# A change to a kernel

A Trainium2 kernel in raw Bass. Each change is traced through the code before it is run; then its result is given, and at the end why.

## The inputs

From the reference program:

~~~python
kernel_name = 'mk_cond_seq_d2_seqx_r2_f1f0e5'
~~~

The reference program's inputs, by name, type and shape:

~~~text
x: float32 [4, 1024, 576]
cond_1152: float32 [4, 576]
L0_cond_W_qkv: float32 [576, 1728]
L0_cond_b_qkv: float32 [1728]
L0_cond_W_proj: float32 [576, 576]
L0_cond_b_proj: float32 [576]
L0_cond_W_fc1: float32 [576, 2304]
L0_cond_b_fc1: float32 [2304]
L0_cond_W_fc2: float32 [2304, 576]
L0_cond_b_fc2: float32 [576]
L0_cond_W_ada: float32 [576, 3456]
L0_cond_b_ada: float32 [3456]
L1_cond_P: float32 [576, 64]
L1_cond_W: float32 [2016, 576]
L1_cond_b: float32 [2016]
~~~

## The kernel

This version passes the check below. Parts that the changes do not touch are left out, as marked.

~~~python
from contextlib import ExitStack
import concourse.bass as bass
from concourse import mybir
F32 = mybir.dt.float32
F32R = mybir.dt.float32r
ALU = mybir.AluOpType
ACT = mybir.ActivationFunctionType
AX = mybir.AxisListType
P = 128
B, L, C = 4, 1024, 576
H = 16
D = C // H
NHEAD = B * H
FF = 4 * C
R = 64
# ... lines 16 to 18 left out
FULL = C // P
REM = C - FULL * P
CPAD = (FULL + 1) * P
GT = 512
SUB = GT // P
HALF = C // 2
START = 1
SQUARINGS = 16
SHIFT_MSA, SCALE_MSA, GATE_MSA, SHIFT_MLP, SCALE_MLP, GATE_MLP, GB_FC2 = range(7)
MOD = (SHIFT_MSA, SCALE_MSA, SHIFT_MLP, SCALE_MLP)
A_TILES = 2 * (FULL + 1)
# ... lines 30 to 32 left out
def raw(ap):
    return ap.bitcast(F32)
def load_split_weight(eng, dst, src, cols, sem):
    for s in range(2):
        eng.dma_start(raw(dst[:, s * FULL:(s + 1) * FULL, :]),
                      src[s, 0:FULL * P, cols].rearrange("(k p) n -> p k n", p=P)).then_inc(sem, 16)
        eng.dma_start(raw(dst[s * REM:(s + 1) * REM, 2 * FULL, :]), src[s, FULL * P:C, cols]).then_inc(sem, 16)
# ... lines 40 to 57 left out
def set_start(eng, sems):
    for s in sems:
        eng.sem_inc(s, START)
def c_slot(half, c):
    return (half * (FULL + 1) + c) % 2
# ... lines 63 to 65 left out
def chain_state(nc, ctx):
    sb = lambda n, s: ctx.enter_context(nc.sbuf_tensor("x_" + n, s, F32))
    return {"m": sb("m", [R, 2 * R]),
            "row": sb("row", [R, 2 * R]),
            "qt": sb("qt", [R, C]),
            "neg": sb("neg", [R, R]),
            "ex": sb("ex", [R, B, 2, R])}
def make_identity(nc, pool, ident, zeroed, made):
    pool.memset(ident[:], 0.0).then_inc(zeroed, 1)
    pool.wait_ge(zeroed, 1)
    pool.affine_select(out=ident[:], in_=ident[:], compare_op=ALU.not_equal, fill=1.0, base=0,
                       pattern=[[-1, P]], channel_multiplier=1).then_inc(made, 1)
def stage_qkv(nc, x, b_qkv, wqkv, mod, q_s, k_s, v_s, weights, state, u_s, rot_s):
# ... lines 79 to 84 stand in the diff
    plan = [(s, d, share, i) for (s, d), share in zip(flat, shares) for i in range(share)]
    assert len(plan) == QKM and all(s.shape[1] == share * 2 * B * BLK for s, _, share, _ in plan)
    with ExitStack() as ctx:
        sb = lambda n, s, d=F32: ctx.enter_context(nc.sbuf_tensor("q_" + n, s, d))
        ps = lambda n, s: ctx.enter_context(nc.psum_tensor("q_psum_" + n, s, F32))
        sem = stage_semaphores(nc, ctx, "q_", reused=True)
        passed = sem("passed")
        w = sb("w", [P, W_TILES, 3 * C], F32R)
        bqk = sb("bqk", [P, QKM])
        bv = sb("bv", [P, C])
        ident = sb("ident", [P, P])
        xt = sb("xt", [P, 2, SUB, C])
        xn = sb("xn", [P, 2, SUB, CPAD])
        md = sb("md", [P, 2, len(MOD) * (FULL + 1)])
# ... lines 99 to 103 left out
        ht = sb("ht", [P, 2, A_TILES, GT], F32R)
        hf = sb("hf", [P, FULL + 1, GT])
        qko = sb("qko", [P, QR, 2, GT], F32R)
        vf = sb("vf", [P, VR, C])
        vo = sb("vo", [P, VR, 2, C], F32R)
        pt = ps("pt", [P, 2, GT])
        pqk = ps("pqk", [P, 3, 512])
# ... lines 111 to 113 left out
        m, row, qt, neg, ex = (state[x] for x in ("m", "row", "qt", "neg", "ex"))
        ones = sb("ones", [R, R])
        zs = sb("zs", [R, R])
        sq = sb("sq", [R, R])
        col = sb("col", [R, 8])
        ut = sb("ut", [R, C])
        us = sb("us", [P, FULL + 1, 2 * R], F32R)
        ro = sb("ro", [R, 2, 2, C], F32R)
        p_x = ps("x", [R, 512])
        p_ee = p_x[:, 2 * R:2 * R + 6 * R].rearrange("p (s n) -> p s n", s=2)[:, :, 0:R]
        p_u = pt[:, 0, 0:(FULL + 1) * R].rearrange("p (k n) -> p k n", n=R)
        halves = ((0, HALF), (HALF, C))
        rows = lambda k: P if k < FULL else REM
        XL = 7
# ... lines 128 to 131 left out
        x_ready, x_link, ones_made = sem("x_ready"), sem("x_link"), sem("ones_made")
        tail, u_turned, us_hi, us_lo = sem("tail"), sem("u_turned"), sem("us_hi"), sem("us_lo")
        ro_ready, ro_hi, ro_lo = sem("ro_ready"), sem("ro_hi"), sem("ro_lo")
        ro_out, u_out = [sem(f"ro_out{i}") for i in range(2)], sem("u_out")
        w_in, zeroed, ident_made = sem("w_in"), sem("zeroed"), sem("ident_made")
        x_in = [sem(f"x_in{i}") for i in range(2)]
        md_in = [sem(f"md_in{i}") for i in range(2)]
        dve_link, var_ready, std_ready, rstd_ready, xn_ready = (
            sem("dve_link"), sem("var_ready"), sem("std_ready"), sem("rstd_ready"), sem("xn_ready"))
        t_ready, hi_ready, full_ready, lo_ready = (
            sem("t_ready"), sem("hi_ready"), sem("full_ready"), sem("lo_ready"))
        qk_ready, qk_hi = sem("qk_ready"), sem("qk_hi")
        qk_lo = [sem(f"qk_lo{i}") for i in range(QR)]
        qk_out = [sem(f"qk_out{i}") for i in range(QR)]
        v_ready, v_hi = sem("v_ready"), sem("v_hi")
        v_full = [sem(f"v_full{i}") for i in range(2)]
        v_lo = [sem(f"v_lo{i}") for i in range(VR)]
        v_out = [sem(f"v_out{i}") for i in range(VR)]
        NK = FULL + 1
        def groups(eng, body):
            with eng.Fori(0, B - 1) as b:
                body(b, 0, False)
                body(b, 1, False)
            body(B - 1, 0, True)
            body(B - 1, 1, True)
# ... lines 157 to 162 stand in the diff
            return QKM * b + (QKM * half + m) // 2
        with nc.Block() as block:
            @block.sync
            def _(sp):
                def load(b, half):
                    sp.dma_start(xt[:, half], x[bass.ds(b * L + half * GT, GT), :]
                                 .rearrange("(t p) c -> p t c", p=P)).then_inc(x_in[half], 16)
                    sp.dma_start(md[:, half], mod[bass.ds(b, 1)].rearrange("a p n -> (a p) n")) \
                      .then_inc(md_in[half], 16)
                load(0, 0)
                load(0, 1)
                load_split_weight(sp, w, wqkv, slice(0, 3 * C), w_in)
                sp.dma_start(bqk[:], b_qkv[0:2 * C].rearrange("(m p) -> p m", p=P),
# ... lines 176 to 184 left out
                def body(b, half, last):
                    g = 2 * b + half
                    if not last:
                        wait_alone(sp, xn_ready, g + 1, passed)
                        sp.wait_ge(lo_ready, NK * (g + 1))
                        load(b + 1, half)
                    for m in range(QKM):
                        sp.wait_ge(qk_lo[m % QR], START + (QKM // QR) * g + m // QR + 1)
                        for name, r0, r1 in (("q", 0, C), ("k", C, 2 * C)):
                            a, z = max(r0, m * P), min(r1, (m + 1) * P)
                            if a < z:
                                dst = q_s if name == "q" else k_s
                                sp.dma_start(
                                    dst[:, bass.ds(b * C + a - r0, z - a), half * GT:(half + 1) * GT]
                                    .rearrange("s f t -> f s t"),
                                    raw(qko[a - m * P:z - m * P, m % QR])).then_inc(qk_out[m % QR], 16)
                        _, dst, share, i = plan[m]
                        sp.wait_ge(w_lo, QKM * g + m + 1)
                        sp.dma_start(dst[:, :, bass.ds((share * g + i) * BLK, BLK)], raw(ws[:, block_slot(half, m)])) \
                          .then_inc(ws_out[block_slot(half, m)], 16)
                        if m + 2 < QKM:
                            load_block(g, half, m + 2)
                        elif not (last and half == 1):
                            load_block(g + 1, 1 - half, m + 2 - QKM)
                    for t in range(SUB):
                        wait_alone(sp, v_lo[t % VR], START + (SUB // VR) * g + t // VR + 1, passed)
                        for s in range(2):
                            sp.dma_start(
                                v_s[s, half * GT + t * P:half * GT + (t + 1) * P, bass.ds(b * C, C)],
                                raw(vo[:, t % VR, s])) \
                              .then_inc(v_out[t % VR], 16)
                groups(nc.sync, body)
                sp.wait_ge(us_lo, 3)
                sp.dma_start(u_s, raw(us[:])).then_inc(u_out, 16)
                for b in range(B):
                    sp.wait_ge(ro_lo, 2 * (b + 1))
                    sp.dma_start(rot_s[b].rearrange("s r c -> r s c"), raw(ro[:, b % 2])).then_inc(ro_out[b % 2], 16)
                sp.wait_ge(u_out, 16)
                for i in range(2):
                    sp.wait_ge(ro_out[i], 16 * B // 2)
                for i in range(2):
                    sp.wait_ge(ws_out[i], START + 16 * QKM * B)
                for m in range(QR):
                    sp.wait_ge(qk_out[m], START + 16 * out_count(m, 2 * B))
                for t in range(VR):
                    sp.wait_ge(v_out[t], START + 32 * (SUB // VR) * 2 * B)
            @block.gpsimd
            def _(pool):
                make_identity(nc, pool, ident, zeroed, ident_made)
                pool.memset(ones[:], 1.0).then_inc(ones_made, 1)
                def normalise(g, half):
                    if not (isinstance(g, int) and g < 2):
                        pool.wait_ge(t_ready, NK * (g - 1))
                    wait_alone(pool, rstd_ready, g + 1, passed)
                    for t in range(SUB):
                        for a, z, o in ((0, C, 0), (FULL * P, C, C)):
                            i = pool.tensor_scalar(xn[:, half, t, o:o + z - a], xt[:, half, t, a:z],
                                                   rstd[:, half, t:t + 1], shift[:, half, t:t + 1],
                                                   ALU.mult, ALU.add)
                    i.then_inc(xn_ready, 1)
                def lows(g, half):
                    for c in range(NK):
                        pool.wait_ge(hi_ready, NK * g + c + 1)
                        pool.wait_ge(full_ready, NK * g + c + 1)
                        pool.tensor_tensor(ht[:, half, NK + c, :], hf[:, c, :], raw(ht[:, half, c, :]), ALU.subtract) \
                            .then_inc(lo_ready, 1)
# ... lines 251 to 253 left out
                def body(b, half, last):
# ... lines 255 to 259 left out
                    for t in range(SUB):
                        pool.wait_ge(v_hi, SUB * g + t + 1)
                        pool.tensor_tensor(vo[:, t % VR, 1], vf[:, t % VR], vo[:, t % VR, 0].bitcast(F32),
                                           ALU.subtract).then_inc(v_lo[t % VR], 1)
                groups(nc.gpsimd, body)
            @block.vector
            def _(dve):
                def link(ins, n):
                    ins.then_inc(dve_link, 1)
                    dve.wait_ge(dve_link, n)
                LINKS = 7
                def row_stats(g, b, half, t):
                    if t == 0:
                        dve.wait_ge(x_in[half], 16 * b + 16)
                    for a in range(2):
                        i = dve.bn_stats(stats[:, t, a], xt[:, half, t, a * HALF:(a + 1) * HALF])
                    if t == SUB - 1:
                        link(i, LINKS * g + 1)
                def statistics(g, half):
                    n = LINKS * g
                    if not (isinstance(g, int) and g < 2):
                        wait_alone(dve, xn_ready, g - 1, passed)
                    for t in range(SUB):
                        i = dve.bn_aggr(mv[:, half, t], stats[:, t].rearrange("p a s -> p (a s)"))
                    link(i, n + 2)
                    ve, std, r0, r2, cor = (small[:, k] for k in range(5))
                    dve.tensor_scalar(ve, mv[:, half, :, 1], LN_EPS, None, ALU.add).then_inc(var_ready, 1)
                    dve.wait_ge(std_ready, g + 1)
                    link(dve.reciprocal(r0, std), n + 3)
                    link(dve.tensor_tensor(r2, r0, r0, ALU.mult), n + 4)
                    link(dve.tensor_tensor(r2, r2, ve, ALU.mult), n + 5)
                    link(dve.tensor_scalar(cor, r2, -0.5, 1.5, ALU.mult, ALU.add), n + 6)
# ... lines 292 to 306 stand in the diff
                    n = XL * j
                    def step(ins, k):
                        ins.then_inc(x_link, 1)
                        dve.wait_ge(x_link, START + n + k)
                    dve.wait_ge(x_ready, j + 1)
                    step(dve.tensor_scalar(zs[:, c], p_x[:, c], 0.0, 2.0, ALU.is_ge, ALU.mult), 1)
                    step(dve.scalar_tensor_tensor(col[:, 6:7], zs[:, c], -1.0, p_x[:, c], ALU.add, ALU.add), 2)
                    step(dve.reciprocal(col[:, 4:5], col[:, 6:7]), 3)
                    step(dve.scalar_tensor_tensor(col[:, 5:6], m[:, c], col[:, 4:5], neg[:, c], ALU.mult,
                                                  ALU.mult), 4)
                    step(dve.scalar_tensor_tensor(m[:, 0:R], p_x[:, 0:R], col[:, 5:6], m[:, 0:R], ALU.mult,
                                                  ALU.add), 5)
                    dve.tensor_scalar(row[:], m[:], ident[0:R, bass.ds(j + 1, 1)], None, ALU.mult) \
                       .then_inc(x_link, 1)
                    dve.scalar_tensor_tensor(ex[:, i % B], ex[:, i % B], 2.0, p_ee, ALU.mult, ALU.add) \
                       .then_inc(x_link, 1)
                dve.memset(raw(us[:]), 0.0).then_inc(us_lo, 1)
                dve.wait_ge(ident_made, 1)
# ... lines 325 to 339 stand in the diff
                                                 qko[:, m % QR, 0].bitcast(F32), ALU.add, ALU.subtract) \
                           .then_inc(qk_lo[m % QR], 1)
# ... lines 342 to 353 stand in the diff
                            dve.wait_ge(v_ready, START + 2 * SUB * g + 2 * t + a + 1)
# ... lines 355 to 404 stand in the diff
                                                          + (1 if SPLIT % QR == m % QR and m > SPLIT else 0)))
                        act.activation(qko[:, m % QR, 0], pqk[:, m % 3], ACT.Identity,
                                       bias=bqk[:, m:m + 1]).then_inc(qk_hi, 1)
                        i, uses = block_slot(half, m), block_uses(b, half, m)
# ... lines 409 to 414 stand in the diff
                        for a in range(2):
# ... lines 416 to 460 stand in the diff
                        pe.wait_ge(qk_lo[m % QR], START + (QKM // QR) * g + m // QR)
                        for n, (a, k) in enumerate(PASSES):
# ... lines 463 to 470 stand in the diff
                            for n, (a, k) in enumerate(PASSES):
                                i = pe.matmul(pv[:, h, 0:HALF], ht[:, half, a, t * P:(t + 1) * P],
# ... lines 473 to 492 stand in the diff
    PAIR = 2
    STEPS = LH * KT // PAIR
    PER_LH = STEPS // LH
    COLS = PAIR * GT
    AHEAD = 3
    LO_AHEAD = 3
    SLOTS = 4
    RING = 8
    SROWS, MROWS = 3 * D, 3 * D + 2
    VLO = 64
    ONES = D
    VW = VLO + D
    SCALE = float(D) ** -0.5
    DVE_LO = (1, 5)
# ... lines 507 to 513 left out
    with ExitStack() as ctx:
        sb = lambda n, s, d=F32: ctx.enter_context(nc.sbuf_tensor("a_" + n, s, d))
        ps = lambda n, s: ctx.enter_context(nc.psum_tensor("a_psum_" + n, s, F32))
# ... lines 517 to 538 left out
        t_ready = sem("t_ready")
# ... lines 540 to 554 left out
        with nc.Block() as block:
            @block.sync
            def _(sp):
                def load(hd, u):
                    for t, tile in ((q_s, qs), (k_s, ks)):
                        for r, s in enumerate((0, 1, 0) if t is q_s else (0, 0, 1)):
                            sp.dma_start(raw(tile[r * D:(r + 1) * D, u]),
                                         t[s, bass.ds(hd * D, D), :]).then_inc(qk_in[u], 16)
                    for s, c in enumerate((0, VLO)):
# ... lines 564 to 580 left out
                def store(hd, lh):
                    cols = slice(lh * GT, (lh + 1) * GT)
                    sp.wait_ge(o_copied[lh], START + hd + 1)
# ... lines 584 to 598 left out
                for lh in range(LH):
                    sp.wait_ge(o_out[lh], START + 16 * STORES * NHEAD)
            @block.gpsimd
            def _(pool):
# ... lines 603 to 605 left out
                def split_max(hd, u):
                    if not (isinstance(hd, int) and hd < 2):
# ... lines 608 to 611 left out
                    pool.tensor_tensor(mh[:, u % 2, KT:2 * KT], mx[:, u % 2], raw(mh[:, u % 2, 0:KT]), ALU.subtract) \
# ... lines 613 to 615 left out
                def body(hd, u, i, last):
                    for s in range(STEPS):
                        if s not in DVE_LO:
                            pool.wait_ge(exp_done, STEPS * hd + s + 1)
                            pool.tensor_tensor(pl[:, s % RING], pf[:, s % RING], raw(ph[:, s % RING]),
                                               ALU.subtract).then_inc(lo_pool, 1)
# ... lines 622 to 625 left out
            def _(dve):
                dve.memset(raw(vs[:, 0]), 1.0).then_inc(first_set_up, 1)
                dve.memset(raw(vs[:, 1:SLOTS]), 1.0).then_inc(set_up, 1)
                def lead_max(n):
                    dve.wait_ge(s_ready, n + 1)
                    dve.tensor_reduce(mx[:, n // KT, n % KT:n % KT + 1], lead_slots[n % 3], AX.X, ALU.max) \
                       .then_inc(s_free, 1)
                def max_tile(hd, u, t):
# ... lines 634 to 636 left out
                    dve.tensor_reduce(mx[:, u % 2, t:t + 1], p_s[:], AX.X, ALU.max).then_inc(s_free, 1)
                def turn(hd, u, puts):
                    if puts is not None:
                        dve.wait_ge(max_in[(u + 2) % SLOTS], START + 64 * puts)
                    dve.wait_ge(mh_lo, hd + 1)
                    dve.transpose(mt[:, u % 2], raw(mh[:, u % 2])).then_inc(m_turned, 1)
                def low(hd, s):
                    dve.wait_ge(exp_done, STEPS * hd + s + 1)
                    dve.tensor_tensor(pl[:, s % RING], p_t[:, s % 2], raw(ph[:, s % RING]), ALU.subtract) \
                       .then_inc(lo_dve, 1)
                def finish_hi(hd, lh):
                    dve.wait_ge(p_free, RING + STEPS * hd + PER_LH * (lh + 1))
                    dve.wait_ge(o_out[lh], START + 16 * STORES * hd)
                    dve.tensor_copy(ob[:, lh], p_o[0:VLO, lh]).then_inc(hi_copied, 1)
                def finish_lo(hd, lh):
                    dve.wait_ge(hi_copied, LH * hd + lh + 1)
                    dve.tensor_tensor(ob[0:D, lh], p_o[VLO:VW, lh], ob[0:D, lh], ALU.add).then_inc(o_copied[lh], 1)
                for n in range(LEAD):
                    lead_max(n)
                    if n == KT:
                        turn(0, 0, None)
# ... lines 658 to 661 left out
                turn(1, 1, None)
                def body(hd, u, i, last):
                    for k in range(1, STEPS + 1):
# ... lines 665 to 667 left out
                        if over and not (last and u >= SLOTS - 2):
                            turn(hd + 2, (u + 2) % SLOTS, i + 1)
# ... lines 670 to 679 left out
            def _(act):
                set_start(act, o_out + max_in + o_copied)
                def body(hd, u, i, last):
                    for s in range(STEPS):
                        act.wait_ge(t_ready, STEPS * hd + s + 1)
                        act.wait_ge(p_free, STEPS * hd + s + 1)
                        act.activation(ph[:, s % RING], p_t[:, s % 2], ACT.Exp, scale=SCALE)
                        full = p_t[:, s % 2] if s in DVE_LO else pf[:, s % RING]
                        act.activation(full, p_t[:, s % 2], ACT.Exp, scale=SCALE).then_inc(exp_done, 1)
                heads(nc.scalar, body)
            @block.tensor
            def _(pe):
# ... lines 692 to 709 left out
                def scores(hd, u, i, s):
                    lh, j = divmod(s, PER_LH)
                    if s == 0:
                        pe.wait_ge(max_in[u], START + 64 * (i + 1))
                    if s >= 2 and s - 2 in DVE_LO:
                        pe.wait_ge(lo_dve, lo_counts(hd, s - 2)[1])
                    elif isinstance(hd, int) and hd == 0 and s < 2:
# ... lines 717 to 723 left out
                    m.then_inc(t_ready, 1)
                def values(hd, u, i, s):
# ... lines 726 to 728 left out
                    if j == 0:
                        pe.wait_ge(o_copied[lh], START + hd)
# ... lines 731 to 756 left out
def stage_proj(nc, o_t, sums, rsums, x, wproj, b_proj, ada, mod, x2_s, h2_s):
    NK = FULL + 1
# ... lines 759 to 762 left out
    ORDER = (("product", 0), ("product", 1), ("operand", 0), ("product", 2), ("operand", 1), ("turn", 0),
             ("turn", 1), ("product", 3), ("operand", 2), ("turn", 2), ("operand", 3), ("turn", 3),
             ("operand", 4), ("turn", 4))
    with ExitStack() as ctx:
        sb = lambda n, s, d=F32: ctx.enter_context(nc.sbuf_tensor("p_" + n, s, d))
        ps = lambda n, s: ctx.enter_context(nc.psum_tensor("p_psum_" + n, s, F32))
# ... lines 769 to 773 left out
        ident = sb("ident", [P, P])
# ... lines 775 to 784 left out
        md = sb("md", [P, 2, len(MOD) * NK])
        x2 = sb("x2", [P, 2, SUB, C])
        xn = sb("xn", [P, SUB, CPAD])
# ... lines 788 to 792 left out
        hf = sb("hf", [P, 2, GT])
        ht = sb("ht", [P, A_TILES, GT], F32R)
# ... lines 795 to 804 left out
        md_in = [sem(f"md_in{i}") for i in range(2)]
# ... lines 806 to 809 left out
        xn_ready = sem("xn_ready")
        x2b_out = [sem(f"x2b_out{i}") for i in range(2)]
        x2b_done = [sem(f"x2b_done{i}") for i in range(2)]
        t_ready, full_ready, lo_ready = sem("t_ready"), sem("full_ready"), sem("lo_ready")
        h_out = [sem(f"h_out{c}") for c in range(NK)]
        def groups(eng, body):
            with eng.Fori(0, B - 1) as b:
                body(2 * b, b, 0, 2)
                body(2 * b + 1, b, 1, 2)
            body(NG - 2, B - 1, 0, 1)
            body(NG - 1, B - 1, 1, 0)
        with nc.Block() as block:
            @block.sync
            def _(sp):
# ... lines 824 to 830 left out
                def load_mod(b, half):
                    sp.dma_start(md[:, half], mod[bass.ds(b, 1)].rearrange("a p n -> (a p) n")) \
                      .then_inc(md_in[half], 16)
# ... lines 834 to 850 left out
                sp.dma_start(raw(w[0:REM, BIAS]), wproj[0, FULL * P:C]).then_inc(w_in, 16)
                sp.wait_ge(set_up, 5)
                sp.wait_ge(bias_lo, 1)
                sp.dma_start(raw(w[REM:REM + 2, BIAS]), raw(bs[:])).then_inc(bias_in, 16)
# ... lines 855 to 865 left out
                def body(g, b, half, more):
# ... lines 867 to 874 left out
                    for c in range(NK):
                        sp.wait_ge(lo_ready, NK * g + c + 3)
# ... lines 877 to 887 left out
                for c in range(NK):
                    sp.wait_ge(h_out[c], START + 16 * NG)
            @block.gpsimd
            def _(pool):
# ... lines 892 to 900 left out
                pool.memset(raw(w[REM:P, BIAS]), 0.0).then_inc(set_up, 1)
                pool.wait_ge(set_up, 4)
                pool.memset(raw(oh[REM:P, :, LOW_REM]), 1.0).then_inc(set_up, 1)
# ... lines 904 to 912 left out
                def body(g, b, half, more):
                    pool.wait_ge(x2_ready, g + 1)
                    pool.dma_start(x2_s[bass.ds(g * GT, GT), :].rearrange("(t p) c -> p t c", p=P), x2[:, half],
                                   accum_op=ALU.add).then_inc(x2b_out[half], 16)
                    for what, n in ORDER:
                        if what == "operand" and more == 2:
                            operand_lo(g + 2, half, n)
                        if what == "turn":
                            pool.wait_ge(full_ready, NK * g + n + 3)
                            pool.tensor_tensor(ht[:, NK + n], hf[:, c_slot(half, n)], raw(ht[:, n]), ALU.subtract) \
                                .then_inc(lo_ready, 1)
                groups(nc.gpsimd, body)
            @block.vector
            def _(dve):
                dve.sem_inc(lo_ready, 2)
# ... lines 928 to 933 left out
                dve.tensor_tensor(bs[:, 1], bf[:], raw(bs[:, 0]), ALU.subtract).then_inc(bias_lo, 1)
# ... lines 935 to 944 left out
                def gate(g, b, half, t, a):
                    if t == 0 and a == 0:
                        dve.wait_ge(x_in[half], 32 * (b + 1))
                        if not (isinstance(g, int) and g < 2):
                            dve.wait_ge(x2b_done[half], START + b)
                    dve.wait_ge(p_ready, 2 * (SUB * g + t) + a + 1)
                    cols = slice(a * HALF, (a + 1) * HALF)
                    dve.tensor_tensor(x2[:, half, t, cols], p_p[:, t % 2, a, 0:HALF], gt[:, half, cols],
                                      ALU.mult).then_inc(gated, 1)
# ... lines 954 to 959 left out
                def statistics(g, half):
                    def link(ins, n):
                        ins.then_inc(link_done, 1)
# ... lines 963 to 973 left out
                    dve.tensor_scalar(ve, mv[:, :, 1], LN_EPS, None, ALU.add).then_inc(var_ready, 1)
# ... lines 975 to 979 left out
                    if not (isinstance(g, int) and g == 0):
                        dve.wait_ge(xn_ready, START + g)
# ... lines 982 to 1006 left out
            def _(act):
                set_start(act, [t_ready, xn_ready] + x2b_done + h_out)
                def sums_hi(g, half):
# ... lines 1010 to 1012 left out
                    act.activation(rs[:, half, 0], rs_f[:, 0:GT], ACT.Copy).then_inc(rs_hi, 1)
                def operand_hi(g, half, c):
# ... lines 1015 to 1017 left out
                    act.activation(oh[:, half, c], of[:, c], ACT.Copy).then_inc(oh_ready, 1)
                act.wait_ge(b_in, 16)
                act.activation(bs[:, 0], bf[:], ACT.Copy).then_inc(bias_hi, 1)
# ... lines 1021 to 1024 left out
                def body(g, b, half, more):
# ... lines 1026 to 1029 left out
                    act.wait_ge(t_ready, START + NK * g)
                    wait_alone(act, rstd_ready, g + 1, passed)
                    for t in range(SUB):
                        for a, z, o in ((0, C, 0), (FULL * P, C, C)):
                            i = act.activation(xn[:, t, o:o + z - a], x2[:, half, t, a:z], ACT.Identity,
                                               bias=shift[:, t:t + 1], scale=rstd[:, t:t + 1])
                    i.then_inc(xn_ready, 1)
                    act.wait_ge(md_in[half], 16 * (b + 1))
                    for what, n in ORDER:
                        if what == "operand" and more == 2:
                            operand_hi(g + 2, half, n)
                        if what == "turn":
                            act.wait_ge(h_out[n], START + 16 * g)
                            act.wait_ge(t_ready, START + NK * g + n + 1)
                            k = 2 * NK + n
                            act.wait_ge(lo_ready, NK * g + n + 1)
                            for dst in (ht[:, n], hf[:, c_slot(half, n)]):
                                i = act.activation(dst, p_t[:, c_slot(half, n)], ACT.Identity,
                                                   bias=md[:, half, k:k + 1], scale=md[:, half, k + NK:k + NK + 1])
                            i.then_inc(full_ready, 1)
                groups(nc.scalar, body)
            @block.tensor
            def _(pe):
# ... lines 1053 to 1072 left out
                pe.sem_inc(full_ready, 2)
# ... lines 1074 to 1083 left out
                def body(g, b, half, more):
                    for what, n in ORDER:
# ... lines 1086 to 1089 left out
                        if what == "turn":
                            if n == 0:
                                pe.wait_ge(xn_ready, START + g + 1)
# ... lines 1093 to 1098 left out
def stage_mlp(nc, h2_s, x2_s, w1_s, b1, w2_s, gates, x3_s):
    FT = FF // P
    GM = GT // 2
    NT = GM // P
    NG = B * L // GM
    RING = 3
# ... lines 1105 to 1107 left out
    with ExitStack() as ctx:
        sb = lambda n, s, d=F32: ctx.enter_context(nc.sbuf_tensor("m_" + n, s, d))
        ps = lambda n, s: ctx.enter_context(nc.psum_tensor("m_psum_" + n, s, F32))
# ... lines 1111 to 1115 left out
        ht = sb("ht", [P, 2, A_TILES, GM], F32R)
# ... lines 1117 to 1129 left out
        h_ready, act_ready, hi_ready, lo_ready, used = (
# ... lines 1131 to 1133 left out
        def groups(eng, body):
            with eng.Fori(0, NG // 2 - 1) as j:
                body(2 * j, j, 0, False)
                body(2 * j + 1, j, 1, False)
            body(NG - 2, NG // 2 - 1, 0, False)
            body(NG - 1, NG // 2 - 1, 1, True)
        with nc.Block() as block:
# ... lines 1141 to 1176 left out
            def _(act):
                set_start(act, [act_ready, gated] + y_out)
                act.wait_ge(bias_in, 16)
                def activate(n, f):
                    act.wait_ge(h_ready, FT * n + f + 1)
                    act.wait_ge(used, FT * n + f + 1)
                    act.activation(af[:, f % RING], p_h[:, f % RING, 0:GM], ACT.Gelu_apprx_tanh,
                                   bias=bias1[:, f:f + 1]).then_inc(act_ready, 1)
# ... lines 1185 to 1197 left out
            def _(dve):
                def high(n, f):
                    dve.wait_ge(act_ready, START + FT * n + f + 1)
                    dve.tensor_copy(ah[:, f % RING], af[:, f % RING]).then_inc(hi_ready, 1)
# ... lines 1202 to 1259 left out
def stage_rotate(nc, x3_s, u_s, rot_s, out):
    NK = FULL + 1
    NG = B * L // GT
    with ExitStack() as ctx:
        sb = lambda n, s, d=F32: ctx.enter_context(nc.sbuf_tensor("r_" + n, s, d))
        ps = lambda n, s: ctx.enter_context(nc.psum_tensor("r_psum_" + n, s, F32))
        sem = stage_semaphores(nc, ctx, "r_")
        ident = sb("ident", [P, P])
        u = sb("u", [P, NK, 2 * R], F32R)
        ro = sb("ro", [P, B, 2, C], F32R)
# ... lines 1270 to 1280 left out
        t_ready, hi_ready, lo_ready = sem("t_ready"), sem("hi_ready"), sem("lo_ready")
# ... lines 1282 to 1284 left out
        def groups(body):
            for g in range(NG):
                body(g, g % 2, g == NG - 1)
        with nc.Block() as block:
            @block.sync
            def _(sp):
                sp.dma_start(raw(u[:]), u_s).then_inc(u_in, 16)
                for g in range(NG):
                    rows = x3_s[g * GT:(g + 1) * GT].rearrange("(t p) c -> p t c", p=P)
# ... lines 1294 to 1348 left out
                def transposes(g, half):
                    pe.wait_ge(x_in[g], 32)
                    for c in range(NK):
                        if NK * g + c >= 2:
                            pe.wait_ge(lo_ready, NK * g + c - 1)
                        for t in range(SUB):
                            i = pe.transpose(p_t[:, c_slot(half, c), t * P:(t + 1) * P],
                                             xt[:, g, t, c * P:(c + 1) * P], ident[:])
                        i.then_inc(t_ready, 1)
# ... lines 1358 to 1384 left out
def stage_prepare(nc, cond, w_ada, b_ada, b_fc2, w_qkv, wqkv_s, p_in, w_skew, b_skew, ada, mod, gates, state):
    NK = FULL + 1
# ... lines 1387 to 1394 left out
    RING = 3
# ... lines 1396 to 1398 left out
    with ExitStack() as ctx:
        sb = lambda n, s, d=F32: ctx.enter_context(nc.sbuf_tensor("c_" + n, s, d))
        ps = lambda n, s: ctx.enter_context(nc.psum_tensor("c_psum_" + n, s, F32))
        sem = stage_semaphores(nc, ctx, "c_", reused=True)
        ident = sb("ident", [P, P])
# ... lines 1404 to 1422 left out
        m, row, qt, neg, ex = (state[x] for x in ("m", "row", "qt", "neg", "ex"))
        upm = sb("upm", [R, R])
        col = sb("col", [R, 8])
        sq = sb("sq", [R, R])
        lst = sb("lst", [R, R])
        phi = sb("phi", [R, R])
        pt = sb("pt", [R, C])
# ... lines 1430 to 1443 left out
        w_turned, wt_ready, v_ready, v_done, up_in = (
# ... lines 1445 to 1452 left out
        rows = lambda k: P if k < FULL else REM
        halves = ((0, HALF), (HALF, C))
# ... lines 1455 to 1468 left out
        with nc.Block() as block:
# ... lines 1470 to 1520 left out
            def _(act):
# ... lines 1522 to 1532 left out
                def high(j):
                    act.wait_ge(wf_in[j % RING], 16 * (j // RING + 1))
                    act.wait_ge(ws_out[j % RING], 16 * (j // RING))
                    act.activation(ws[:, j % RING, 0], wf[:, j % RING], ACT.Copy).then_inc(w_hi, 1)
# ... lines 1537 to 1580 left out
            def _(dve):
# ... lines 1582 to 1603 left out
                step(dve.tensor_copy(pt[:, 512:C], p_w[0:R, 1, 0:C - 512]), "pt")
# ... lines 1605 to 1623 left out
                step(dve.tensor_copy(qt[:, HALF:C], p_w[0:R, 1, 0:HALF]), "qt")
# ... lines 1625 to 1639 left out
                scale = 2.0 ** -SQUARINGS
# ... lines 1641 to 1745 left out
def build(nc, x, cond, w_qkv, b_qkv, w_proj, b_proj, w_fc1, b_fc1, w_fc2, b_fc2, w_ada, b_ada, p_in, w_skew, b_skew,
          out):
    scratch = lambda name, *shape: nc.dram_tensor(name, shape, F32, kind="Internal").ap()
# ... lines 1749 to 1755 left out
    u_s = scratch("u_s", P, FULL + 1, 2 * R)
# ... lines 1757 to 1800 left out
~~~

## The check

Each version is built for the chip and then run in the instruction-level simulator with its race detector on. The run must end, and the outputs must be finite and agree with the reference within bounds. A version can fail by a data race, a semaphore race, a deadlock, NaN or inf, wrong values, a read of memory that it has not written, or a refusal by the build. The simulator fills memory that was never written with NaN and refuses most reads of bytes that still belong to an earlier tile.

## Change 1, to the kernel above

~~~diff
--- before.py
+++ after.py
@@ -79,6 +79,7 @@
     QKM = 2 * C // P
     QR, VR = 3, 2
     CHAIN_TILES = (5, 6, 7, 8)
+    LAST_TILES = tuple(range(1, QKM))
     BLK = sum(src.shape[0] * src.shape[1] for src, _ in weights) // P // (QKM * 2 * B)
     flat = [flat_split(src, dst) for src, dst in weights]
     shares = [s.shape[1] // (2 * B * BLK) for s, _ in flat]
@@ -157,6 +158,8 @@
         SPLIT = C // P
         def out_count(slot, g):
             return (QKM // QR + (1 if SPLIT % QR == slot else 0)) * g
+        def chain_tiles(end):
+            return LAST_TILES if end else CHAIN_TILES
         def block_slot(half, m):
             return (QKM * half + m) % 2
         def block_uses(b, half, m):
@@ -292,15 +295,14 @@
                     link(dve.tensor_tensor(rstd[:, half], r0, cor, ALU.mult), n + 7)
                     dve.scalar_tensor_tensor(shift[:, half], mv[:, half, :, 0], -1.0, rstd[:, half],
                                              ALU.mult, ALU.mult).then_inc(rstd_ready, 1)
-                def fulls(g, b, half):
-                    for c in range(NK):
-                        dve.wait_ge(hi_ready, NK * g + c + 1)
-                        if c == 0:
-                            dve.wait_ge(md_in[half], 16 * b + 16)
-                        if not (isinstance(g, int) and g == 0):
-                            dve.wait_ge(lo_ready, NK * (g - 1) + c + 1)
-                        dve.tensor_scalar(hf[:, c, :], pt[:, c_slot(half, c), :], md[:, half, NK + c:NK + c + 1],
-                                          md[:, half, c:c + 1], ALU.mult, ALU.add).then_inc(full_ready, 1)
+                def full(g, b, half, c):
+                    dve.wait_ge(hi_ready, NK * g + c + 1)
+                    if c == 0:
+                        dve.wait_ge(md_in[half], 16 * b + 16)
+                    if not (isinstance(g, int) and g == 0):
+                        dve.wait_ge(lo_ready, NK * (g - 1) + c + 1)
+                    dve.tensor_scalar(hf[:, c, :], pt[:, c_slot(half, c), :], md[:, half, NK + c:NK + c + 1],
+                                      md[:, half, c:c + 1], ALU.mult, ALU.add).then_inc(full_ready, 1)
                 def chain_step(g, i):
                     j = PER * g + i
                     c = bass.ds(j, 1)
@@ -325,15 +327,35 @@
                 for t in range(SUB):
                     row_stats(0, 0, 0, t)
                 statistics(0, 0)
-                fulls(0, 0, 0)
                 for t in range(SUB):
                     row_stats(1, 0, 1, t)
                 statistics(1, 1)
+                for c in range(NK):
+                    full(0, 0, 0, c)
                 dve.wait_ge(w_in, 16 * 6)
+                def tail_step(ins, k):
+                    ins.then_inc(tail, 1)
+                    dve.wait_ge(tail, k)
+                def scale_u():
+                    dve.wait_ge(x_link, START + XL * R)
+                    tail_step(dve.tensor_tensor(sq[:], zs[:], ident[0:R, 0:R], ALU.mult), 1)
+                    tail_step(dve.tensor_reduce(col[:, 3:4], sq[:], AX.X, ALU.add), 2)
+                    tail_step(dve.tensor_scalar(col[:, 7:8], col[:, 3:4], -1.0, 1.0, ALU.mult, ALU.add), 3)
+                    dve.tensor_scalar(ut[:], qt[:], col[:, 7:8], None, ALU.mult).then_inc(tail, 1)
+                def u_lo():
+                    dve.wait_ge(us_hi, 2)
+                    dve.tensor_tensor(us[:, 0:FULL, R:2 * R], p_u[:, 0:FULL], raw(us[:, 0:FULL, 0:R]), ALU.subtract) \
+                       .then_inc(us_lo, 1)
+                    dve.tensor_tensor(us[0:REM, FULL, R:2 * R], p_u[0:REM, FULL], raw(us[0:REM, FULL, 0:R]),
+                                      ALU.subtract).then_inc(us_lo, 1)
+                def rotation_lo(b):
+                    for h, (a, z) in enumerate(halves):
+                        dve.wait_ge(ro_hi, 2 * b + h + 1)
+                        dve.tensor_tensor(ro[:, b % 2, 1, a:z], pqk[0:R, h, 0:HALF], raw(ro[:, b % 2, 0, a:z]),
+                                          ALU.subtract).then_inc(ro_lo, 1)
                 def body(b, half, last):
                     g = 2 * b + half
-                    if not (last and half == 1):
-                        fulls(g + 1, b + half, 1 - half)
+                    end = last and half == 1
                     for m in range(QKM):
                         dve.wait_ge(qk_hi, QKM * g + m + 1)
                         dve.scalar_tensor_tensor(qko[:, m % QR, 1], pqk[:, m % 3], bqk[:, m:m + 1],
@@ -342,12 +364,16 @@
                         dve.wait_ge(w_hi, QKM * g + m + 1)
                         i = block_slot(half, m)
                         dve.tensor_tensor(ws[:, i, 1], wf[:, i], raw(ws[:, i, 0]), ALU.subtract).then_inc(w_lo, 1)
+                        if m < NK and not end:
+                            full(g + 1, b + half, 1 - half, m)
                         if not last and m < SUB:
                             row_stats(g + 2, b + 1, half, m)
                         if not last and m == SUB:
                             statistics(g + 2, half)
-                        if m in CHAIN_TILES:
-                            chain_step(g, CHAIN_TILES.index(m))
+                        if m in chain_tiles(end):
+                            chain_step(g, chain_tiles(end).index(m))
+                    if end:
+                        scale_u()
                     for t in range(SUB):
                         dve.wait_ge(v_lo[t % VR], START + (SUB // VR) * g + t // VR)
                         for a in range(2):
@@ -355,50 +381,47 @@
                             dve.tensor_tensor(vf[:, t % VR, a * HALF:(a + 1) * HALF], pv[:, a, 0:HALF],
                                               bv[:, a * HALF:(a + 1) * HALF], ALU.add) \
                                .then_inc(v_full[a], 1)
-                        chain_step(g, len(CHAIN_TILES) + t)
+                        if not end:
+                            chain_step(g, len(CHAIN_TILES) + t)
+                        if end and t == 0:
+                            u_lo()
+                        if end:
+                            rotation_lo(t)
                 groups(nc.vector, body)
-                def tail_step(ins, k):
-                    ins.then_inc(tail, 1)
-                    dve.wait_ge(tail, k)
-                dve.wait_ge(x_link, START + XL * R)
-                tail_step(dve.tensor_tensor(sq[:], zs[:], ident[0:R, 0:R], ALU.mult), 1)
-                tail_step(dve.tensor_reduce(col[:, 3:4], sq[:], AX.X, ALU.add), 2)
-                tail_step(dve.tensor_scalar(col[:, 7:8], col[:, 3:4], -1.0, 1.0, ALU.mult, ALU.add), 3)
-                dve.tensor_scalar(ut[:], qt[:], col[:, 7:8], None, ALU.mult).then_inc(tail, 1)
-                dve.wait_ge(us_hi, 2)
-                dve.tensor_tensor(us[:, 0:FULL, R:2 * R], p_u[:, 0:FULL], raw(us[:, 0:FULL, 0:R]), ALU.subtract) \
-                   .then_inc(us_lo, 1)
-                dve.tensor_tensor(us[0:REM, FULL, R:2 * R], p_u[0:REM, FULL], raw(us[0:REM, FULL, 0:R]),
-                                  ALU.subtract).then_inc(us_lo, 1)
-                for b in range(B):
-                    for h, (a, z) in enumerate(halves):
-                        dve.wait_ge(ro_hi, 2 * b + h + 1)
-                        dve.tensor_tensor(ro[:, b % 2, 1, a:z], pqk[0:R, h, 0:HALF], raw(ro[:, b % 2, 0, a:z]),
-                                          ALU.subtract).then_inc(ro_lo, 1)
             @block.scalar
             def _(act):
                 set_start(act, [x_link, v_ready] + qk_lo + v_full + v_lo + ws_out + qk_out + v_out)
                 def root(g):
                     act.wait_ge(var_ready, g + 1)
                     act.activation(small[:, 1], small[:, 0], ACT.Sqrt).then_inc(std_ready, 1)
-                def his(g, b, half):
-                    for c in range(NK):
-                        act.wait_ge(t_ready, NK * g + c + 1)
-                        if c == 0:
-                            act.wait_ge(md_in[half], 16 * b + 16)
-                            if not (isinstance(g, int) and g < 2):
-                                act.wait_ge(v_ready, START + 2 * SUB * (g - 1))
-                        act.activation(ht[:, half, c, :], pt[:, c_slot(half, c), :], ACT.Identity,
-                                       bias=md[:, half, c:c + 1], scale=md[:, half, NK + c:NK + c + 1]) \
-                           .then_inc(hi_ready, 1)
+                def high(g, b, half, c):
+                    act.wait_ge(t_ready, NK * g + c + 1)
+                    if c == 0:
+                        act.wait_ge(md_in[half], 16 * b + 16)
+                        if not (isinstance(g, int) and g < 2):
+                            act.wait_ge(v_ready, START + 2 * SUB * (g - 1))
+                    act.activation(ht[:, half, c, :], pt[:, c_slot(half, c), :], ACT.Identity,
+                                   bias=md[:, half, c:c + 1], scale=md[:, half, NK + c:NK + c + 1]) \
+                       .then_inc(hi_ready, 1)
+                def u_hi():
+                    act.wait_ge(u_turned, 1)
+                    act.wait_ge(us_lo, 1)
+                    act.activation(us[:, 0:FULL, 0:R], p_u[:, 0:FULL], ACT.Copy).then_inc(us_hi, 1)
+                    act.activation(us[0:REM, FULL, 0:R], p_u[0:REM, FULL], ACT.Copy).then_inc(us_hi, 1)
+                def rotation_hi(b):
+                    if b >= 2:
+                        act.wait_ge(ro_out[b % 2], 16 * (b // 2))
+                    for h, (a, z) in enumerate(halves):
+                        act.wait_ge(ro_ready, 2 * b + h + 1)
+                        act.activation(ro[:, b % 2, 0, a:z], pqk[0:R, h, 0:HALF], ACT.Copy).then_inc(ro_hi, 1)
                 root(0)
-                his(0, 0, 0)
                 root(1)
+                for c in range(NK):
+                    high(0, 0, 0, c)
                 act.wait_ge(w_in, 16 * 6)
                 def body(b, half, last):
                     g = 2 * b + half
-                    if not (last and half == 1):
-                        his(g + 1, b + half, 1 - half)
+                    end = last and half == 1
                     for m in range(QKM):
                         act.wait_ge(qk_ready, QKM * g + m + 1)
                         act.wait_ge(qk_out[m % QR], START + 16 * (out_count(m % QR, 1) * g + m // QR
@@ -409,6 +432,8 @@
                         act.wait_ge(wf_in[i], 16 * (uses + 1))
                         act.wait_ge(ws_out[i], START + 16 * uses)
                         act.activation(ws[:, i, 0], wf[:, i], ACT.Copy).then_inc(w_hi, 1)
+                        if m < NK and not end:
+                            high(g + 1, b + half, 1 - half, m)
                         if not last and m == SUB:
                             root(g + 2)
                     for t in range(SUB):
@@ -416,45 +441,54 @@
                             act.wait_ge(v_full[a], START + SUB * g + t + 1)
                         act.wait_ge(v_out[t % VR], START + 32 * ((SUB // VR) * g + t // VR))
                         act.activation(vo[:, t % VR, 0], vf[:, t % VR], ACT.Copy).then_inc(v_hi, 1)
+                        if end and t == 0:
+                            u_hi()
+                        if end:
+                            rotation_hi(t)
                 groups(nc.scalar, body)
-                act.wait_ge(u_turned, 1)
-                act.wait_ge(us_lo, 1)
-                act.activation(us[:, 0:FULL, 0:R], p_u[:, 0:FULL], ACT.Copy).then_inc(us_hi, 1)
-                act.activation(us[0:REM, FULL, 0:R], p_u[0:REM, FULL], ACT.Copy).then_inc(us_hi, 1)
-                for b in range(B):
-                    if b >= 2:
-                        act.wait_ge(ro_out[b % 2], 16 * (b // 2))
-                    for h, (a, z) in enumerate(halves):
-                        act.wait_ge(ro_ready, 2 * b + h + 1)
-                        act.activation(ro[:, b % 2, 0, a:z], pqk[0:R, h, 0:HALF], ACT.Copy).then_inc(ro_hi, 1)
             @block.tensor
             def _(pe):
                 pe.wait_ge(ident_made, 1)
-                def transposes(g, half):
-                    pe.wait_ge(xn_ready, g + 1)
-                    for c in range(NK):
-                        if not (isinstance(g, int) and g == 0 and c < 2):
-                            pe.wait_ge(hi_ready, NK * g + c - 1)
-                            pe.wait_ge(full_ready, NK * g + c - 1)
-                        for t in range(SUB):
-                            i = pe.transpose(pt[:, c_slot(half, c), t * P:(t + 1) * P],
-                                             xn[:, half, t, c * P:(c + 1) * P], ident[:])
-                        i.then_inc(t_ready, 1)
+                def turn(g, half, c):
+                    if c == 0:
+                        pe.wait_ge(xn_ready, g + 1)
+                    if not (isinstance(g, int) and g == 0 and c < 2):
+                        pe.wait_ge(hi_ready, NK * g + c - 1)
+                        pe.wait_ge(full_ready, NK * g + c - 1)
+                    for t in range(SUB):
+                        i = pe.transpose(pt[:, c_slot(half, c), t * P:(t + 1) * P],
+                                         xn[:, half, t, c * P:(c + 1) * P], ident[:])
+                    i.then_inc(t_ready, 1)
+                def turn_u():
+                    pe.wait_ge(tail, 4)
+                    pe.wait_ge(full_ready, NK * 2 * B)
+                    for k in range(NK):
+                        i = pe.transpose(p_u[0:rows(k), k], ut[:, k * P:k * P + rows(k)], ident[0:R, 0:R])
+                    i.then_inc(u_turned, 1)
+                def rotation(b):
+                    if b == 0:
+                        for i in range(QR):
+                            pe.wait_ge(qk_lo[i], START + (QKM // QR) * 2 * B)
+                    for h, (a, z) in enumerate(halves):
+                        if b:
+                            pe.wait_ge(ro_lo, 2 * (b - 1) + h + 1)
+                        pe.matmul(pqk[0:R, h, 0:HALF], ex[:, b, 1], ut[:, a:z], start=True, stop=True) \
+                          .then_inc(ro_ready, 1)
                 def chain_step(g, i):
                     j = PER * g + i
                     wait_alone(pe, x_link, START + XL * j, passed)
                     pe.matmul(p_x[:, 0:2 * R], ones[:], row[:], start=True, stop=True)
                     for s in range(2):
-                        x = pe.matmul(p_x[:, (1 + s) * 2 * R:(2 + s) * 2 * R], ex[:, i % B, 1 - s],
-                                      ex[:, i % B].rearrange("p s n -> p (s n)"), start=True, stop=True)
+                        x = pe.matmul(p_x[:, (2 + 3 * s) * R:(3 + 3 * s) * R], ex[:, i % B, 1 - s], ex[:, i % B, s],
+                                      start=True, stop=True)
                     x.then_inc(x_ready, 1)
-                transposes(0, 0)
+                for c in range(NK):
+                    turn(0, 0, c)
                 pe.wait_ge(ones_made, 1)
                 pe.wait_ge(w_in, 16 * 6)
                 def body(b, half, last):
                     g = 2 * b + half
-                    if not (last and half == 1):
-                        transposes(g + 1, 1 - half)
+                    end = last and half == 1
                     pe.wait_ge(hi_ready, NK * (g + 1))
                     pe.wait_ge(lo_ready, NK * (g + 1))
                     for m in range(QKM):
@@ -463,8 +497,10 @@
                             i = pe.matmul(pqk[:, m % 3], w[:, k, m * P:(m + 1) * P], ht[:, half, a, :],
                                           start=(n == 0), stop=(n == len(PASSES) - 1))
                         i.then_inc(qk_ready, 1)
-                        if m in CHAIN_TILES:
-                            chain_step(g, CHAIN_TILES.index(m))
+                        if m < NK and not end:
+                            turn(g + 1, 1 - half, m)
+                        if m in chain_tiles(end):
+                            chain_step(g, chain_tiles(end).index(m))
                     for t in range(SUB):
                         for h in range(2):
                             pe.wait_ge(v_full[h], START + SUB * g + t)
@@ -473,20 +509,13 @@
                                               w[:, k, 2 * C + h * HALF:2 * C + (h + 1) * HALF],
                                               start=(n == 0), stop=(n == len(PASSES) - 1))
                             i.then_inc(v_ready, 1)
-                        chain_step(g, len(CHAIN_TILES) + t)
+                        if not end:
+                            chain_step(g, len(CHAIN_TILES) + t)
+                        if end and t == 0:
+                            turn_u()
+                        if end:
+                            rotation(t)
                 groups(nc.tensor, body)
-                pe.wait_ge(tail, 4)
-                for k in range(NK):
-                    i = pe.transpose(p_u[0:rows(k), k], ut[:, k * P:k * P + rows(k)], ident[0:R, 0:R])
-                i.then_inc(u_turned, 1)
-                for i in range(QR):
-                    pe.wait_ge(qk_lo[i], START + (QKM // QR) * 2 * B)
-                for b in range(B):
-                    for h, (a, z) in enumerate(halves):
-                        if b:
-                            pe.wait_ge(ro_lo, 2 * (b - 1) + h + 1)
-                        pe.matmul(pqk[0:R, h, 0:HALF], ex[:, b, 1], ut[:, a:z], start=True, stop=True) \
-                          .then_inc(ro_ready, 1)
 def stage_attention(nc, q_s, k_s, v_s, o_t, sums, ada, gates2, x2_s):
     KT = L // P
     LH = L // GT
~~~

### Trace

1. Hunks in order:
- `LAST_TILES` = 1..8 and `chain_tiles(end)`: placement of the chain steps in the last group.
- DVE `fulls` becomes `full(g, b, half, c)`: hf, pt, md, `full_ready`.
- DVE prologue: `statistics(1, 1)` now precedes the five `full(0, 0, 0, c)`. `tail_step`, `scale_u`, `u_lo`, `rotation_lo` are defined ahead of the body.
- DVE body: `full(g + 1, ...)` at m < 5; in the end group chain steps at m = 1..8, then `scale_u()`, and `u_lo` and `rotation_lo(t)` in the v loop.
- ACT: `his` becomes `high`; `root(1)` precedes the highs; `u_hi` and `rotation_hi(t)` move into the v loop of the end group.
- PE: `transposes` becomes `turn`; `turn_u` and `rotation(t)` move into the v loop; the chain matmuls write narrower ranges of p_x.
- SP and Pool code is not altered.

2. Numbers: NK = 5, SUB = 4, QKM = 9, QR = 3, VR = 2, B = 4, groups g = 0..7, R = 64. Chain steps: groups 0..6 run 4 at m = 5..8 and 4 in the v loop. Group 7 runs 8 at m = 1..8, with index 0..7. The total is 64, with j = 8g + i unchanged, so `START + XL * R` = START + 448 is reached before `scale_u` proceeds.

3. Do the narrowed chain matmuls land where they are read? For s = 0 the output is p_x columns 128..192, with lhsT ex[1] and rhs ex[0]. For s = 1 it is columns 320..384, with lhsT ex[0] and rhs ex[1]. `p_ee` takes columns 128..512 in two rows of 192 and keeps 0:64 of each, namely 128..192 and 320..384. Previously those same columns held the same products. Each matmul has start=True and nothing accumulates across them, so clearing the bank's bits costs no data.

4. Prologue order. DVE runs statistics(0), row_stats(1), statistics(1), then the fulls; ACT runs root(0), root(1), then the highs. `statistics(1, 1)` waits on `std_ready` 2, which comes from root(1), which waits on `var_ready` 2. No high or full is needed for that. `stats` is shared, but the bn_aggr of group 0 is linked by `link(i, n + 2)` before row_stats(1) overwrites it. `small` is linked through n + 7. PE turn c = 2 needs hi_ready 1 and full_ready 1, which follow. Pool lines 251-253 are left out, but neither lows(0) nor normalise(1) would be needed by statistics(1).

5. Interleaved turn/high/full, first trip g = 0: turn(1, 1, 0) waits `xn_ready` 2 and hi/full_ready 4, both provided by the prologue and Pool. At m = 2 it waits 6, which is item 5, done by ACT and DVE after m = 0. Slot (5·half + c) % 2 equals the item number mod 2, and item n waits for n - 1 completed, so the slot's previous user n - 2 has been read. A middle trip, g = 3, m = 4: item 24 waits 23, produced at m = 2. ACT and DVE do not read one pt bank together, since `full` waits `hi_ready` NK*g + c + 1.

6. WAR on ht: high(g + 1) at c = 0 waits `v_ready` START + 8g, meaning all v matmuls through group g - 1, the last users of ht[1 - half]. On the first trip that is START, already set. hf is held by `lo_ready` NK*g + c + 1. md[1 - half] is not reloaded in body g, because SP loads md[half] there. These places are ordered.

7. Last group, PE: `turn_u` writes pt bank 0 after tail 4 and full_ready 40, so all pt readers are done. `rotation(0)` waits qk_lo[i] ≥ START + 24, which covers the last readers of pqk. Later rotations wait `ro_lo` 2(b - 1) + h + 1, the DVE read of that bank. u_hi waits `u_turned` and `us_lo` 1 (the memset), and u_lo waits `us_hi` 2. The banks stay apart from pv.

8. Last group, ACT, by hand:
- t = 0: v_hi becomes 29; u_hi; rotation_hi(0), with no ro_out wait.
- t = 1: v_hi 30; rotation_hi(1), with no ro_out wait.
- t = 2: v_hi 31; then rotation_hi(2) meets `act.wait_ge(ro_out[b % 2], 16 * (b // 2))`, i.e. ro_out[0] ≥ 16.
Who raises ro_out[0]? It is SP's `sp.dma_start(rot_s[b]..., raw(ro[:, b % 2])).then_inc(ro_out[b % 2], 16)` for b = 0. ro_out is absent from ACT's `set_start` list, and SP's final wait is `16 * B // 2` = 32 for two stores per slot, without a START, so no initial value meets the wait.

9. Can SP reach that store? It stands after `groups(nc.sync, body)`. In body g = 7, SP's v loop at t = 3 does `wait_alone(sp, v_lo[t % VR], START + (SUB // VR) * g + t // VR + 1, passed)`: v_lo[1] ≥ START + 14 + 1 + 1 = START + 16. Slot 1 gets two increments a group, so the sixteenth is Pool's t = 3 of group 7. Pool first executes `pool.wait_ge(v_hi, SUB * g + t + 1)` = 32. The 32nd v_hi is ACT's t = 3 activation, which follows rotation_hi(2) in ACT's program. ACT is stopped there with v_hi = 31.

10. The cycle is therefore ACT (ro_out[0] ≥ 16) → SP's rotation store → SP's t = 3 wait on v_lo[1] → Pool's v_hi ≥ 32 → ACT's t = 3. Does another path break it? DVE at t = 3 only adds into vf; it never writes v_hi or v_lo. Before the change ACT's `ro_out` wait came after its own groups, so SP could finish its v loop first; that separation is gone while SP's order stayed. Timing does not matter.

11. Remaining places. PE at t = 2 waits for ro_lo of rotation 1, which is supplied. `scale_u` on DVE comes before any v work of group 7, and its waits come from PE chain steps already issued at m ≤ 8. Neither race nor stall shows there. The new operands are the same tensors on the same engines as before.

12. Weighing: the arithmetic, pt slots, ht reuse and pqk reuse hold. The circular wait at t = 2 of the last group is certain on every schedule, and no earlier race or refusal appears in the printed lines. The kernel is expected to stop in stage_qkv, with ACT, SP and Pool waiting on one another.

Verdict before the run: it deadlocks (chance of passing: 3 in 100).

### Result

The version deadlocked.

~~~text
DeadlockException: Deadlock detected!
simulate(): machine quiescent with 16 timeline(s) still parked — deadlock:
  Core 0: ACT waits for SP, SP waits for PL, PL waits for ACT.
  The program has branches, so an instruction said to be still to come may never run.
  Core 0: ACT is stuck at I-4148 (EventSemaphore, just before kernel.py:416): q_ro_out0 (Sem156) is 0 and must be >= 16. SP I-1878 (DMACopy, kernel.py:224) would add 16, but comes 4 instructions after I-1872, where SP is stuck; 1 more instruction would add to it.
  Core 0: SP is stuck at I-1872 (EventSemaphore, just before kernel.py:215): q_v_lo1 (Sem188) is 16 and must be >= 17. PL I-2097 (TensorTensor, kernel.py:265) would add 1, but PL is stuck at it.
  Core 0: PL is stuck at I-2097 (TensorTensor, kernel.py:265): q_v_hi (Sem184) is 31 and must be >= 32. ACT I-4155 (Activation, kernel.py:443) would add 1, but comes 4 instructions after I-4148, where ACT is stuck.
  Core 0: PE is stuck at I-5662 (Matmult, kernel.py:475): q_ro_lo (Sem155) is 4 and must be >= 5. DVE I-3508 (TensorTensor,
~~~

## Trying a fix

Steps 8 to 10 found it: q_ro_out0 0 of 16, q_v_lo1 16 of 17, q_v_hi 31 of 32. PE's q_ro_lo, 4 of 5, follows; the message is cut at DVE. SP must issue each rotation store inside group 7's v loop; u_s may stay, since nobody awaits u_out earlier.

~~~diff
--- before.py
+++ after.py
@@ -217,10 +217,11 @@
                                 raw(vo[:, t % VR, s])) \
                               .then_inc(v_out[t % VR], 16)
+                        if last and half == 1:
+                            sp.wait_ge(ro_lo, 2 * (t + 1))
+                            sp.dma_start(rot_s[t].rearrange("s r c -> r s c"), raw(ro[:, t % 2])) \
+                              .then_inc(ro_out[t % 2], 16)
                 groups(nc.sync, body)
                 sp.wait_ge(us_lo, 3)
                 sp.dma_start(u_s, raw(us[:])).then_inc(u_out, 16)
-                for b in range(B):
-                    sp.wait_ge(ro_lo, 2 * (b + 1))
-                    sp.dma_start(rot_s[b].rearrange("s r c -> r s c"), raw(ro[:, b % 2])).then_inc(ro_out[b % 2], 16)
                 sp.wait_ge(u_out, 16)
                 for i in range(2):
~~~

Store 0 needs only `ro_lo` 2, which DVE gives at t = 0, so ACT's wait at t = 2 is met; store 1 serves t = 3 likewise. SP's new waits hold back later v stores, but each rotation depends only on its own or earlier trips. SUB equals B, so four stores still give 32 over two slots. The remaining risk is a race in left-out lines or one that the stall hid, which weighs little. Chance of passing: 88 in 100.

The patched version passed the check.

The run confirms the cure; the patched version was not run on a chip. "SP must issue each rotation store inside group 7's v loop" is too strong: store 0 alone breaks the circle, since ACT's t = 3 copy precedes its wait for `ro_out[1]`. Moving stores 1 to 3 as well makes SP's v stores at t = 2 and 3 wait for rotations 1 and 2. ACT's and PE's moved work stays.

## Why change 1 failed

The rule: a store that frees a buffer must not stand, in its issuing engine's program order, behind a wait that only work after the reuse wait can meet. It comes from the code's waits and program order. Before the change, all v copies preceded the reuse wait. A chip would hang too: the Trainium skill's page on debugging hangs lists an unsatisfiable set of semaphore waits as a cause.

The trace in hindsight. The verdict before the run was right, and steps 8 to 10 decided it.

Step 10 is false in "DVE at t = 3 only adds into vf": in the last group that trip also runs `rotation_lo(3)`, and DVE never gets there in the failing version, since `rotation_lo(2)` at t = 2 waits for `ro_hi` 5. The conclusion stands, because DVE increments neither v_hi nor v_lo.

Step 11 is inexact in saying that the waits of `scale_u` "come from PE chain steps": `x_link` and `tail` are raised by DVE's own instructions, and PE's chain steps only raise the `x_ready` that DVE's chain steps wait for. Its finding that `scale_u` does not stall stands.

Step 7's "The banks stay apart from pv" rested on a left-out declaration; the patched version ran through those lines without a reported race. The stop in group 7 already showed that the prologue of step 4 and the interleaving of step 5 did not stall. The trace named no second fault, and the patched version showed none.

To carry over. When a buffer-reuse wait is moved earlier in one engine's program, check where the storing engine issues the store that meets it, and whether a wait before that store needs, directly or through other engines, work that now follows the reuse wait.
